# A change to a kernel

A Trainium2 kernel in raw Bass. Each change is traced through the code before it is run; then its result is given, and at the end why.

## The inputs

The reference program's inputs, by name, type and shape:

~~~text
L0_attn_x: float32 [2, 1024, 128]
L0_attn_Wq: float32 [128, 128]
L0_attn_bq: float32 [128]
L0_attn_Wk: float32 [128, 1024]
L0_attn_bk: float32 [1024]
L0_attn_Wv: float32 [128, 1024]
L0_attn_bv: float32 [1024]
L0_attn_Wo: float32 [1024, 128]
L0_attn_bo: float32 [128]
L0_attn_Wc: float32 [8, 64]
L0_ffn_group_centroids: float32 [8, 128]
L0_ffn_expert_centroids: float32 [32, 128]
L0_ffn_bias: float32 [32]
L0_ffn_wg: float32 [32, 128, 256]
L0_ffn_wu: float32 [32, 128, 256]
L0_ffn_wd: float32 [32, 256, 128]
L0_ffn_sg: float32 [128, 256]
L0_ffn_su: float32 [128, 256]
L0_ffn_sd: float32 [256, 128]
~~~

## The kernel

This version passes the check below. Parts that the changes do not touch are left out, as marked.

~~~python
from contextlib import ExitStack
import concourse.bass as bass
from concourse import mybir
F32 = mybir.dt.float32
F32R = mybir.dt.float32r
BF16 = mybir.dt.bfloat16
U32 = mybir.dt.uint32
I32 = mybir.dt.int32
ALU = mybir.AluOpType
ACT = mybir.ActivationFunctionType
AX = mybir.AxisListType
P = 128
B, T, D = 2, 1024, 128
NT = B * T // P
HT = T // P
# ... lines 16 to 18 left out
HID = 256
HC = HID // P
# ... lines 21 to 26 left out
DX = D + 8
X_TOK, X_EXP = D, D + 1
RES = K * B * T
LAYER = 2 * RES
NH, LAT, HD = 16, 64, 8
HG = 4
# ... lines 33 to 39 stand in the diff
LN_PART = {(0, 0): 0, (0, 1): 1, (1, None): 2, (2, 0): 3, (2, 1): 4, (3, None): 5, (4, None): 6, (5, 0): 7, (5, 1): 8}
LN_LAST = ((0, HT - 2), (HT - 2, HT))
C_ID, C_TRI, C_CS, C_ONE, C_I8, C_I32 = 0, 128, 256, 384, 512, 520
C_SQ, C_LQ, C_SK, C_LK, C_S2, C_L2, C_EPS = 552, 553, 554, 555, 556, 557, 558
C_TOK, C_EID, C_K, C_N = 560, 576, 581, 585
ROUTES = [(0, 0, HT // 2), (0, HT // 2, HT), (1, 0, HT), (0, 0, HT), (1, 0, HT - 2), (1, HT - 2, HT)]
# ... lines 46 to 48 left out
TC = 256
NCH = T // TC
VISITS = [(0, g, tuple(range(NCH))) for g in range(NG)] + [(1, g, tuple(range(NCH - 1))) for g in range(NG - 1)] +\
    [(1, NG - 1, tuple(range(NCH)))] + [(1, g, (NCH - 1,)) for g in range(NG - 2, -1, -1)]
STEPS = [(v, c, j, p) for v, (b, g, chunks) in enumerate(VISITS) for c in chunks for j in range(2 * c + 1, -1, -1) for p in range(2)]
UNITS = [(v, c) for v, (b, g, chunks) in enumerate(VISITS) for c in chunks]
FIRST = [min(n for n, s in enumerate(STEPS) if s[0] == v) for v in range(len(VISITS))]
HALF = min(n for n, s in enumerate(STEPS) if VISITS[s[0]][0] == 1)
UNIT_FIRST = [min(n for n, s in enumerate(STEPS) if s[:2] == unit) for unit in UNITS]
UNIT_STEP = [max(n for n, s in enumerate(STEPS) if s[:2] == unit) for unit in UNITS]
UNIT_OF = [UNITS.index(s[:2]) for s in STEPS]
DIAG = [n for n, (v, c, j, p) in enumerate(STEPS) if j >= 2 * c]
U_LAST = len(UNITS) - 1
LOADED = [v for v in range(len(VISITS)) if v < 2 or VISITS[v][:2] != VISITS[v - 2][:2]]
LAG = 3
V_LN1, V_X, V_J, V_ROUTE, V_C = 1, 2, 3, NG, NG + 1
COMB_STEPS = (20, 24, 28, 32)
V_LAST = len(VISITS) - 1
TAIL = len(STEPS) + 1000
# ... lines 68 to 71 left out
SCAT_LAST = list(range(S_COUNT + 3, len(STEPS) + 5))
def steps_of(b):
    return range(HALF) if b == 0 else range(HALF, len(STEPS))
def step_width(n):
    v, c, j, p = STEPS[n]
    return P if j == 2 * c + 1 else TC
def row_items(v):
    items = []
    for U, (vu, c) in enumerate(UNITS):
        if vu == v:
            pieces = [("R", i, k, min(TC, (i + 1) * P - k * TC), hp, (i, k, hp) == (2 * c + 1, c, 1))
# ... lines 83 to 92 left out
    for at, h in ((30, 0), (6, 1)):
        if v == V_X + h:
            items[at:at] = [("J", 1, q, h) for q in range(2)]
# ... lines 96 to 101 left out
N_EARLY = PLAIN.index((0, ("T", 1))) + 1
def row_steps():
    steps, end = [-1] * N_EARLY, 0
    for v, visit in enumerate(VISITS):
        mine = [k for k, (vk, item) in enumerate(PLAIN) if vk == v and k >= N_EARLY]
        last = max(UNIT_FIRST[U] for U, (vu, c) in enumerate(UNITS) if vu == v) - 2
        begin = 0 if v == 0 else max(end, FIRST[v - 1] + 4)
        steps += [begin + i * (last - begin) // len(mine) for i in range(len(mine))]
        end = last
    for U, unit in enumerate(UNITS):
        assert U < 2 or steps[PLAIN.index((unit[0], ("T", U)))] < UNIT_FIRST[U]
    assert steps == sorted(steps)
    return steps
ROWS = sorted([(step, 0, k, *PLAIN[k]) for k, step in enumerate(row_steps())] +
              [(step, 1, k, V_LAST, item) for k, (step, item) in enumerate(EXTRA)])
ROW_STEP = [row[0] for row in ROWS]
ROW_ITEMS = [row[3:] for row in ROWS]
ROW_NUMBER = {item if item[0] != "R" else (v, item): k for k, (v, item) in enumerate(ROW_ITEMS)}
LAST_ROWS = [k for k, step in enumerate(ROW_STEP) if step == TAIL]
def rows_at(step):
    return [k for k, s in enumerate(ROW_STEP) if s == step]
EVAC, RECIP, SCALE_AT, DRAIN = LAG + 1, LAG + 5, LAG + 10, 16
def units_at(step, delay, b):
    return [U for U, s in enumerate(UNIT_STEP) if s + delay == step and VISITS[UNITS[U][0]][0] == b]
LAST = [(0, 1), (1, 3), (3, 6), (6, 8)]
# ... lines 127 to 134 stand in the diff
    xbuf = nc.dram_tensor("xbuf", [SLOTS, DX], F32).ap()
    ybuf = nc.dram_tensor("ybuf", [RES, D], F32).ap()
    qkbuf = nc.dram_tensor("qkbuf", [B, 2, NH, RW, T], F32).ap()
    x_t = x.rearrange("b (n p) d -> p (b n) d", p=P)
    out_t = out.rearrange("b (n p) d -> p (b n) d", p=P)
    with ExitStack() as ctx:
        def sb(name, shape, dt=F32):
            return ctx.enter_context(nc.sbuf_tensor(name, shape, dt))
        def sem(name):
            return ctx.enter_context(nc.semaphore(name))
        PS = ctx.enter_context(nc.psum_tensor("PS", [P, 8, 512], F32))
        def flat(b0, n):
            return PS[:, b0:b0 + n, :].rearrange("p b n -> p (b n)")
        cst = sb("cst", [P, C_N])
        identb = sb("identb", [P, P], BF16)
        trib = sb("trib", [P, P], BF16)
        onesb = sb("onesb", [P, P], BF16)
        causS = sb("causS", [P, P], BF16)
# ... lines 153 to 187 left out
        sdw = sb("sdw", [P, HC, D])
        yg = sb("yg", [P, HT, K, D])
        wv_in = sb("wv_in", [P, NH * LAT])
# ... lines 191 to 195 left out
        Kz = [sb(f"Kz{i}", [P, HG, T], F32R) for i in range(2)]
        mxp = sb("mxp", [P, HT, NCH, HG])
        mxm = sb("mxm", [P, HT, HG])
        M = sb("M", [P, HT, HG, RW])
        pT = sb("pT", [P, 4, 512])
        wq = sb("wq", [P, NH * HD])
        wk = sb("wk", [P, NH * HD])
        qkb = sb("qkb", [P, 2])
        stage = [[sb(f"stage{i}{a}", [P, 512], F32R) for a in range(2)] for i in range(2)]
        den = [sb(f"den{i}", [P, TC]) for i in range(2)]
        rden = [sb(f"rden{i}", [P, 2, TC]) for i in range(2)]
        wcw = pT[:, 0, 0:2 * P - 2 * HD]
        wcT = wcw[:, P - 2 * HD:P].rearrange("p (a d) -> p a d", a=2)
        wq_in = pT[:, 2, 0:P]
        bq2 = pT[0:2, 2, P:2 * P]
# ... lines 211 to 217 stand in the diff
                v = area[:, at:at + shape]
                views.append(v.rearrange(pattern, **sizes) if pattern else v)
                at += shape
# ... lines 221 to 230 stand in the diff
        hp = area_o[:, 2 * HC * 512:2 * HC * 512 + HC * PAIR].rearrange("p (c n) -> p c n", c=HC)
        xeT0, xeT1 = parts(area_o, 4 * HC * 512, *[(PAIR, None, None)] * 2)
        xeT = [xeT0, xeT1]
        rows = (PAIR, "p (t d) -> p t d", dict(d=D))
        xrows = (PT * DX, "p (t d) -> p t d", dict(d=DX))
        yo0, yo1 = parts(area_o, 4 * HC * 512 + 2 * PAIR, rows, rows)
        yo = [yo0, yo1]
        yh, = parts(area_o, 0, (HT * K * D, "p (t k d) -> p t k d", dict(t=HT, k=K)))
        wkT, = parts(area_o, 0, (NH * LAT, None, None))
        wide = (2 * HID, "p (a n) -> p a n", dict(a=2))
        deep = (2 * HC * D, "p (a c n) -> p a c n", dict(a=2, c=HC))
        wgt0, wgt1, wut0, wut1, wdt0, wdt1, xe0, xe1 = parts(
            area_v, 0, wide, wide, wide, wide, deep, deep, xrows, xrows)
# ... lines 244 to 295 left out
        gath = [sem(f"gath{t}") for t in range(HT)]
        gath_h = [sem(f"gath_h{q}") for q in range(len(LAST))]
        term = sem("term")
        total = sem("total")
        last_x = sem("last_x")
# ... lines 301 to 307 stand in the diff
        qk_out = [sem(f"qk_out{j}") for j in range(2)]
        qk_in = [sem(f"qk_in{j}") for j in range(2)]
        qk_const = sem("qk_const")
        qk_half = sem("qk_half")
        m_ready = sem("m_ready")
        st_ready = sem("st_ready")
        exp_done = sem("exp_done")
        pv_done = sem("pv_done")
        den_ready = sem("den_ready")
        y_free = sem("y_free")
# ... lines 318 to 321 left out
        last_norm = sem("last_norm")
# ... lines 323 to 325 left out
        ident = cst[:, C_ID:C_ID + P]
# ... lines 327 to 329 left out
        def _(sp):
# ... lines 331 to 333 left out
            sp.dma_start(cst[:], consts).then_inc(s_const, 16)
# ... lines 335 to 340 left out
            zt = Kz[0][:].rearrange("p h t -> p (h t)").bitcast(F32)
# ... lines 342 to 352 left out
            for a in range(2):
                sp.dma_start(wcT[a * LAT:(a + 1) * LAT, a, :], WcT).then_inc(s_w, 16)
# ... lines 355 to 359 left out
            for k in range(2):
                sp.dma_start(yb_flat[:, k * HG * T:(k + 1) * HG * T], zt).then_inc(s_filly, 16)
            for b in range(B):
                sp.dma_start(qkbuf[b, 0, :, 0:R0, :], Kz[0][:, 1, :].bitcast(F32)).then_inc(qk_const, 16)
                sp.dma_start(qkbuf[b, 1, :, 2:R0, :], Kz[0][0:(R0 - 2) * NH, 1, :].bitcast(F32)).then_inc(qk_const, 16)
                sp.dma_start(qkbuf[b, 1, :, 0:2, :],
                             rden[0][0:4 * NH].rearrange("p a t -> p (a t)")).then_inc(qk_const, 16)
# ... lines 367 to 406 left out
            def projected(k):
                _, b, q, half = ROW_ITEMS[k][1]
                n = 4 * b + 2 * half + q
                cols = slice(512 * half, 512 * half + 512)
                high, low = stage[n % 2]
                sp.wait_ge(row_done, k + 1)
                for r, part in enumerate((high, high, low) if q == 0 else (high, low, high)):
                    sp.dma_start(qkbuf[b, q, :, R0 + HD * r:R0 + HD * r + HD, cols], part[:].bitcast(F32))\
                        .then_inc(qk_out[n % 2], 16)
            def visit_in(v, cols, arrived):
                b, g, chunks = VISITS[v]
                heads = qkbuf[b, :, HG * g:HG * g + HG, :, cols]
                sp.dma_start(Qx[v % 2][:, cols].bitcast(F32), heads[0].rearrange("h r t -> (h r) t")).then_inc(arrived, 16)
                for hh in range(HG):
                    sp.dma_start(Kz[v % 2][RW * hh:RW * hh + RW, hh, cols].bitcast(F32), heads[1, hh]).then_inc(arrived, 16)
            def spread_sums(U):
# ... lines 423 to 425 left out
                for hh in range(HG):
                    for a in range(2):
                        first = LAT * (hh % 2) + RW * a
                        sp.dma_start(rden[U % 2][first:first + RW, hh // 2, :], den[U % 2][RW * hh:RW * hh + RW, :])\
                            .then_inc(rep_done[U % 2], 16)
            for h in range(2):
# ... lines 432 to 440 left out
                visit_in(0, slice(512 * h, 512 * h + 512), (qk_half, qk_in[0])[h])
            visit_in(1, slice(0, T), qk_in[1])
            for step in range(len(STEPS) + DRAIN):
                for b in range(B):
                    for U in units_at(step, RECIP + 2, b):
                        if U < U_LAST:
                            spread_sums(U)
                for k in rows_at(step):
                    if ROW_ITEMS[k][1][0] == "J":
                        projected(k)
                if step in FIRST[1:-1] and FIRST.index(step) + 1 in LOADED:
                    v = FIRST.index(step) + 1
                    if v == NG:
                        for j in range(2):
                            sp.wait_ge(qk_out[j], 16 * 6 * 2)
                    sp.wait_ge(st_ready, step)
                    visit_in(v, slice(0, T), qk_in[v % 2])
            sp.wait_ge(pv_done, len(STEPS))
            expert_pairs(1)
            for q, (t0, t1) in enumerate(LAST):
# ... lines 461 to 472 left out
        def _(pool):
            def zero_k(k, done):
                nc.gpsimd.memset(Kz[k][:].rearrange("p h t -> p (h t)").bitcast(F32), 0.0).then_inc(done, 1)
# ... lines 476 to 481 left out
            def scatter_one(L, H, t, k):
                for f, route in enumerate(ROUTES):
# ... lines 484 to 488 left out
            def heads(b):
                for N in steps_of(b):
                    for U in units_at(N, SCALE_AT, b):
                        if U < U_LAST:
                            scale(U)
                    scatter_some(N)
                for step in range(steps_of(b)[-1] + 1, steps_of(b)[-1] + 1 + DRAIN):
                    for U in units_at(step, SCALE_AT, b):
                        if U < U_LAST:
                            scale(U)
                    scatter_some(step)
            def scatter_some(step):
                for H, steps in enumerate((SCAT_STEPS, SCAT_LAST)):
                    if step in steps:
                        tk = steps.index(step)
# ... lines 504 to 510 stand in the diff
            def results(L):
                pool.wait_ge(s_filly, 32)
                if L:
                    pool.wait_ge(comb, NT)
                with pool.Fori(0, NPAIR // 2) as it:
                    for j in range(2):
                        for a, tiles in enumerate(((0, 1), (2, 3, 4))):
                            pool.wait_ge(y_sb, it * 4 + (2 * NPAIR * L + 2 * j + a + 3))
                            pool.sem_inc(y_begun, 1)
                            for t in tiles:
                                pool.indirect_dma_start(
                                    ybuf[:, :], bass.IndirectOffsetOnAxis(ap=yidx[:, j, t:t + 1], axis=0),
                                    yo[j][:, t, :], None, bounds_check=RES - 1, oob_is_err=False).then_inc(y_out[j], 16)
            scatter(0, 0, 0, HT)
# ... lines 525 to 531 stand in the diff
                scatter_one(1, 1, tk // K, tk % K)
            results(1)
        @block.scalar
        def _(act):
            act.wait_ge(s_const, 16)
            n_tables = [0]
            def load_table(function):
                nc.scalar.activation(table[:, n_tables[0]:n_tables[0] + 1], cst[0:1, C_ONE:C_ONE + 1], function)
                n_tables[0] += 1
            def ln_std_dev(r, part=None):
                a, b = LN_FIRST[part] if r in (0, 2) else LN_LAST[part] if r == 5 else (0, HT)
                if not part or r == 5:
                    load_table(ACT.Sqrt)
                act.wait_ge(ln_stat, LN_PART[r, part] + 1)
                nc.scalar.activation(std[:, a:b], mv[:, a:b, 1], ACT.Sqrt, bias=cst[:, C_EPS:C_EPS + 1])
# ... lines 547 to 550 left out
            def ln_scaled(r, H, halves=(0, 1)):
                for q in halves:
                    act.wait_ge(xnT_ps, 2 * LN_TURN[r] + q + 1)
                    nc.scalar.activation(xnT[:, H * T + 512 * q:H * T + 512 * q + 512], PS[:, q, :], ACT.Copy)\
                        .then_inc(xnT_ready, 1)
            def gates(f):
                H, a, b = ROUTES[f]
                load_table(ACT.Exp)
                act.wait_ge(gd_ready, f + 1)
                nc.scalar.activation(ge[:, H, a:b], gd[:, H, a:b], ACT.Exp).then_inc(ge_ready, 1)
# ... lines 561 to 564 left out
            def silu_rows(L, q):
                for c in range(HC):
# ... lines 567 to 586 left out
            def turned(L, it, j):
                act.wait_ge(xeT_ps, it * 2 + (NPAIR * L + j + 1))
                nc.scalar.activation(xeT[j][:], flat(0, 2)[:, 0:PAIR], ACT.Copy).then_inc(xeT_sb, 1)
            def pair(L, it, j):
                for a in range(2):
                    for c in range(HC):
# ... lines 593 to 596 left out
                    turned(L, it + j, 1 - j)
            def high_part(k):
                _, b, q, half = ROW_ITEMS[k][1]
                n = 4 * b + 2 * half + q
                act.wait_ge(row_ps, k + 1)
# ... lines 602 to 629 stand in the diff
                for j in tiles:
                    if b and j == 2:
                        ln_std_dev(4)
# ... lines 633 to 641 stand in the diff
                        ln_std_dev(3)
                    for k in rows_at(N):
                        if ROW_ITEMS[k][1][0] == "J":
                            high_part(k)
                    if N == FIRST[V_ROUTE] + 1:
                        gates(L1)
                    if N == S_ROWS:
                        ln_std_dev(5, 0)
                    if N == S_GATE:
                        gates(4)
# ... lines 652 to 659 stand in the diff
            for H in range(2):
                if H:
                    ln_std_dev(1)
                else:
                    ln_std_dev(0, 0)
# ... lines 665 to 678 left out
            load_table(ACT.Exp)
# ... lines 680 to 685 left out
            for t in range(LAST_PE + 1):
                if t < LAST_PE:
                    if t in dict(LAST):
                        act.wait_ge(gath_h[[t0 for t0, t1 in LAST].index(t)], 16)
                    for k in range(K):
                        ins = nc.scalar.activation(yh[:, t, k, :], yh[:, t, k, :], ACT.Copy,
                                                   scale=gate[:, 1, t * K + k:t * K + k + 1])
                    ins.then_inc(term, 1)
                if t:
                    act.wait_ge(total, t)
                    nc.scalar.activation(xs[:, HT + t - 1, :], PS[:, (t - 1) % 4, 0:D], ACT.Copy).then_inc(last_x, 1)
        @block.vector
        def _(dve):
# ... lines 699 to 703 left out
            tt, ts, stt = nc.vector.tensor_tensor, nc.vector.tensor_scalar, nc.vector.scalar_tensor_tensor
# ... lines 705 to 714 left out
            nc.vector.memset(den[0][:], 0.0).then_inc(y_ps, 2)
            nc.vector.memset(gsum[:], 0.0)
            link(nc.vector.memset(mxm[:], 0.0))
            def halves():
                dve.wait_ge(s_const, 16)
                nc.vector.tensor_copy(identb[:], ident)
                nc.vector.tensor_copy(trib[:], cst[:, C_TRI:C_TRI + P])
                nc.vector.tensor_copy(onesb[:], cst[:, C_ONE:C_ONE + P])
                link(nc.vector.tensor_copy(causS[:], cst[:, C_CS:C_CS + P]))
                nc.vector.memset(gsum[:], 0.0).then_inc(s_cst, 1)
            def centroid_squares():
                dve.wait_ge(s_cen, 48)
                link(tt(cenn[:], cen[:], cen[:], ALU.mult))
                nc.vector.tensor_reduce(csq[:, 0:1], cenn[:], AX.X, ALU.add).then_inc(s_csq, 1)
            def centroids():
# ... lines 730 to 732 left out
                ts(cenn[:], cen[:], csq[:, 3:4], None, ALU.mult).then_inc(s_cnn, 1)
            def fold():
                dve.wait_ge(s_w, N_W)
                dve.wait_ge(s_wk, 1)
                ts(wq[:], wq_in, SCALE, None, ALU.mult)
                nc.vector.tensor_copy(wk[:], PS[:, 6, 0:P])
                ts(qkb[:, 0:1], PS[:, 7, 2 * P:2 * P + 1], SCALE, None, ALU.mult)
# ... lines 740 to 754 left out
            def ln_spread(r, part, a, b):
# ... lines 756 to 758 left out
            def ln_rows(r, H, part, a, b):
                dve.wait_ge(ln_std, LN_PART[r, part] + 1)
                link(nc.vector.reciprocal(rstd[:, a:b], std[:, a:b]))
                link(tt(rn[:, a:b], dev[:, a:b], rstd[:, a:b], ALU.mult))
# ... lines 763 to 766 left out
                for t in range(a, b):
                    ts(xn[:, H * HT + t, 0:D], xs[:, H * HT + t, :], mv[:, t, 0:1], rstd[:, t:t + 1], ALU.subtract, ALU.mult)\
# ... lines 769 to 783 left out
            def route_scores(f):
# ... lines 785 to 793 left out
                link(tt(gs[:, a:b], sc[:, :, 0:G], rn[:, a:b].unsqueeze(2).broadcast_to([P, n, G]), ALU.mult))
                tt(es[:, a:b], sc[:, :, G:G + E], rn[:, a:b].unsqueeze(2).broadcast_to([P, n, E]), ALU.mult)\
                    .then_inc(sc_read if f <= L1 else row_done, 1)
            def route_groups(f):
# ... lines 798 to 803 left out
                link(tt(es[:, a:b], es[:, a:b], ebb[:].unsqueeze(1).broadcast_to([P, n, E]), ALU.add))
# ... lines 805 to 811 left out
                link(tt(geq[:, a * KG:b * KG], cst[:, C_I8:C_I8 + G].unsqueeze(1).broadcast_to([P, n * KG, G]),
                        idf[:, a:b].rearrange("p t k -> p (t k)").unsqueeze(2).broadcast_to([P, n * KG, G]), ALU.is_equal))
                link(nc.vector.tensor_reduce(gm[:, a:b], geq[:, a * KG:b * KG].rearrange("p (t k) g -> p t g k", k=KG), AX.X, ALU.add))
                ts(pen[:, a:b], gm[:, a:b], 1.0e9, -1.0e9, ALU.mult, ALU.add)
                gmf = gm[:, a:b].rearrange("p t g -> p (t g)").unsqueeze(2).broadcast_to([P, n * G, EG])
                pnf = pen[:, a:b].rearrange("p t g -> p (t g)").unsqueeze(2).broadcast_to([P, n * G, EG])
                mkf = mk[:, a:b].rearrange("p t (g e) -> p (t g) e", e=EG)
                link(tt(mkf, es[:, a:b].rearrange("p t (g e) -> p (t g) e", e=EG), gmf, ALU.mult))
                link(tt(mkf, mkf, pnf, ALU.add))
            def route_experts(f):
# ... lines 822 to 826 left out
                tt(gd[:, H, a:b], v8[:, a:b, 0:K], v8[:, a:b, 0:1].broadcast_to([P, n, K]), ALU.subtract).then_inc(gd_ready, 1)
# ... lines 828 to 831 left out
            def route_hot(f):
                H, a, b = ROUTES[f]
                n = b - a
                link(tt(oh[:, a * K:b * K], cst[:, C_I32:C_I32 + E].unsqueeze(1).broadcast_to([P, n * K, E]),
                        eif[:, a:b].rearrange("p t k -> p (t k)").unsqueeze(2).broadcast_to([P, n * K, E]), ALU.is_equal))
# ... lines 837 to 839 left out
            def route_slots(f, counts=None):
# ... lines 841 to 845 left out
                tt(ge[:, H, a:b], ge[:, H, a:b], gsum[:, a:b].unsqueeze(2).broadcast_to([P, n, K]), ALU.mult)
# ... lines 847 to 850 left out
                link(tt(pc[:, a * K:b * K].rearrange("p (t k) e -> p t k e", k=K), oh[:, a * K:b * K].rearrange("p (t k) e -> p t k e", k=K),
                        cnt.unsqueeze(2).broadcast_to([P, n, K, E]), ALU.mult))
                link(nc.vector.tensor_reduce(pos[:, a * K:b * K], pc[:, a * K:b * K], AX.X, ALU.add))
                ts(over[:, a * K:b * K], pos[:, a * K:b * K], float(CAP), float(SKIP), ALU.is_gt, ALU.mult)
                ts(keep[:, a * K:b * K], pos[:, a * K:b * K], float(CAP), 0.5, ALU.is_le, ALU.mult)
                link(stt(slf[:, a * K:b * K], eif[:, a:b].rearrange("p t k -> p (t k)"), float(CAP), pos[:, a * K:b * K], ALU.mult, ALU.add))
                nc.vector.tensor_copy(xn[:, H * HT + a:H * HT + b, X_EXP:X_EXP + K], eif[:, a:b])
                ts(xn[:, H * HT + a:H * HT + b, X_TOK], cst[:, C_TOK + H * HT + a:C_TOK + H * HT + b],
                   float(LAYER if f >= L1 else 0), None, ALU.add)
                link(tt(gate[:, H, a * K:b * K], ge[:, H, a:b].rearrange("p t k -> p (t k)"), keep[:, a * K:b * K], ALU.mult))
# ... lines 861 to 867 left out
            def hidden_rows(L, q):
                for c in range(HC):
# ... lines 870 to 873 left out
                    tt(hb[q % 2][:, c, :], sil[q % 2][:, c, :], PS[:, 4 + c, :], ALU.mult).then_inc(sh_h, 1)
            def shared_x(L, q):
                dve.wait_ge(sh_y, 4 * L + q + 1)
                xq = xs[:, 4 * q:4 * q + 4, :].rearrange("p t d -> p (t d)")
                stt(xq, PS[:, 6 + q % 2, :], 0.5, xq, ALU.mult, ALU.add).then_inc(sh_x, 1)
            def result_rows(L, it, j):
# ... lines 880 to 882 left out
                tt(hit[:], xe[j][:, :, X_EXP:X_EXP + K], eid[:].unsqueeze(2).broadcast_to([P, PT, K]), ALU.is_equal)\
# ... lines 884 to 886 left out
                tt(hit[:], hit[:], cst[:, C_K:C_K + K].unsqueeze(1).broadcast_to([P, PT, K]), ALU.mult).then_inc(idx_step, 1)
# ... lines 888 to 895 left out
            def experts(L):
                link(nc.vector.tensor_copy(eid[:], cst[:, C_EID:C_EID + PT]))
# ... lines 898 to 900 left out
            def two_pairs(L, it):
                for j in range(2):
                    result_rows(L, it, j)
                    for a in range(2):
                        for c in range(HC):
# ... lines 906 to 908 left out
                            tt(hp[:, c, a * CAP:(a + 1) * CAP], sil[a][:, c, 0:CAP], PS[:, 4 + c, 0:CAP], ALU.mult)\
# ... lines 910 to 925 left out
            def combine_tiles(H, y, tiles, wait_results):
                n, first = len(tiles), n_dve[0] + 1
                for k in range(K):
                    for i, t in enumerate(tiles):
# ... lines 930 to 934 left out
                        ins = stt(xt, y[:, t, k, :], gate[:, H, t * K + k:t * K + k + 1], xt, ALU.mult, ALU.add)
# ... lines 936 to 954 left out
            def max_parts(c):
                two = slice(2 * c, 2 * c + 2)
                link(nc.vector.tensor_reduce(mxm[:, two], mxp[:, two].rearrange("p i c h -> p i h c"), AX.X, ALU.max))
                link(ts(M[:, two, :, 0].bitcast(F32R), mxm[:, two], -1.0, None, ALU.mult))
                stt(M[:, two, :, 1].bitcast(F32R), mxm[:, two], -1.0, M[:, two, :, 0], ALU.mult, ALU.subtract)\
                    .then_inc(m_ready, 1)
            def q_with_max(k):
                v, c = UNITS[ROW_ITEMS[k][1][1]]
                dve.wait_ge(row_ps, k + 1)
                q = Qx[v % 2][:, c * TC:(c + 1) * TC]
                tt(q, PS[:, k % 2, 0:TC], q.bitcast(F32), ALU.add).then_inc(row_done, 1)
# ... lines 966 to 969 left out
            def row_item(k):
                Gi, item = ROW_ITEMS[k]
                if item[0] == "J":
                    low_part(k)
                elif item[0] == "R":
                    row_max(Gi, k)
                elif item[0] == "T":
                    q_with_max(k)
                elif item[0] == "X":
                    ln1_half(k)
                elif item[0] == "O":
                    dve.wait_ge(row_ps, k + 1)
                    xt = xs[:, HT + item[1], :]
                    tt(xt, PS[:, k % 2, 0:D], xt, ALU.add).then_inc(row_done, 1)
                elif item[0] == "Y":
                    dve.wait_ge(row_ps, k + 1)
                    dve.wait_ge(v_ps, 2 * HT)
                    nc.vector.tensor_copy(xnT[:, T + item[1] * P:T + item[2] * P], PS[:, k % 2, 0:(item[2] - item[1]) * P]).then_inc(row_done, 1)
                elif item[0] == "S":
                    route_scores(item[1])
                else:
                    f = item[1]
                    H, a, b = ROUTES[f]
                    dve.wait_ge(row_ps, k + 1)
# ... lines 994 to 1000 stand in the diff
                    ins.then_inc(rec_ready, 1)
            def inverses(step, b):
                for half in range(2):
                    for U in units_at(step, RECIP + half, b):
                        invert(U, half)
            def heads(b):
                for N in steps_of(b):
# ... lines 1008 to 1010 left out
                    for k in rows_at(N):
                        row_item(k)
# ... lines 1013 to 1017 left out
                    for at, step in ((S_GROUP, route_groups), (S_EXP, route_experts), (S_HOT, route_hot)):
                        if N == at:
# ... lines 1020 to 1022 left out
                for step in range(steps_of(b)[-1] + 1, steps_of(b)[-1] + 1 + DRAIN):
                    inverses(step, b)
            def last_stats(part):
                dve.wait_ge(row_done, ROW_NUMBER["O", LN_LAST[part][1] - 1] + 1)
                ln_stats(1, *LN_LAST[part])
                ln_spread(5, part, *LN_LAST[part])
# ... lines 1029 to 1037 stand in the diff
                for k in LAST_ROWS[0:2]:
                    row_item(k)
                last_stats(1)
                ln_rows(5, 1, 1, *LN_LAST[1])
                for k in LAST_ROWS[2:4]:
                    row_item(k)
# ... lines 1044 to 1046 left out
                row_item(LAST_ROWS[4])
# ... lines 1048 to 1057 left out
            def add_x(b, i):
                dve.wait_ge(wo_ps, HT * b + i + 1)
                xt = xs[:, HT * b + i, :]
                tt(xt, PS[:, 2 + i % 2, 0:D], xt, ALU.add).then_inc(wo_x, 1)
# ... lines 1062 to 1079 left out
            for k in range(2):
                row_item(k)
            dve.wait_ge(comb, HT)
            ln_half(1)
            for k in range(2, N_EARLY):
                row_item(k)
# ... lines 1086 to 1096 left out
        def _(pe):
            mm = nc.tensor.matmul
# ... lines 1099 to 1107 left out
            def scores(f, r):
                H, a, b = ROUTES[f]
                pe.wait_ge(xnT_ready, 2 * LN_TURN[r] + (1 if b < HT else 2))
                for t in range(a, b):
                    c0 = (H * HT + t) * P
                    ins = mm(PS[:, score_bank(f), t * (G + E):(t + 1) * (G + E)], xnT[:, c0:c0 + P], cenT[:], start=True, stop=True)
                ins.then_inc(sc_ready, 1)
            def counts(f, bank=None):
# ... lines 1116 to 1119 left out
                for j in range(t1 - 1):
# ... lines 1121 to 1123 left out
                    mm(cols(a, t1).rearrange("p (t e) -> p t e", e=E), onesb[:],
                       sel[:, j:j + 1, :].broadcast_to([P, t1 - a, E]), start=(j == 0), stop=False, skip_group_check=True)
                mm(cols(t0, t1), trib[:], sel[:, t0:t1, :].rearrange("p t e -> p (t e)"), start=False, stop=True,
                   skip_group_check=True).then_inc(cum_ready if bank is None else row_ps, 1)
# ... lines 1128 to 1133 left out
            def down_rows(L, q):
# ... lines 1135 to 1137 left out
                for c in range(HC):
                    for t in range(4):
                        ins = mm(PS[:, 6 + q % 2, t * D:(t + 1) * D], hb[q % 2][:, c, t * P:(t + 1) * P], sdw[:, c, :],
                                 start=(c == 0 and t == 0), stop=(c == HC - 1), skip_group_check=True)
                ins.then_inc(sh_y, 1)
            def gate_up_rows(L, q):
                for c in range(HC):
                    n = 8 * L + 2 * q + c
                    if q:
                        pe.wait_ge(sh_h, n - 1)
                    rhs = xnT[:, 512 * q:512 * q + 512]
                    mm(PS[:, 2 + c, :], sgw[:, c * P:(c + 1) * P], rhs, start=True, stop=True)
                    mm(PS[:, 4 + c, :], suw[:, c * P:(c + 1) * P], rhs, start=True, stop=True).then_inc(sh_gu, 1)
# ... lines 1151 to 1157 stand in the diff
                out_early(two[0])
                replicate()
                pe.wait_ge(row_done, two[1] - 1)
                out_early(two[1])
                pe.wait_ge(last_norm, 1)
                for k in two:
                    out_late(k)
                gate_up_rows(1, 1)
                for k in LAST_ROWS[2:4]:
                    row_item(k)
                down_rows(1, 0)
                row_item(LAST_ROWS[4])
                gate_up_rows(1, 2)
                down_rows(1, 1)
                gate_up_rows(1, 3)
                down_rows(1, 2)
# ... lines 1174 to 1184 stand in the diff
            def experts(L):
                pe.wait_ge(sh_x, 4 * L + 4)
                turn(L, 0, 0)
                with pe.Fori(0, NPAIR // 2 - 1) as it:
                    for j in range(2):
# ... lines 1190 to 1192 left out
            def turn(L, it, j):
                pe.wait_ge(x_in[j], it * 16 + (16 * NPAIR // 2 * L + 16))
                for t in range(PT):
                    ins = nc.tensor.transpose(flat(0, 2)[:, t * P:(t + 1) * P], xe[j][:, t, 0:D], ident)
# ... lines 1197 to 1213 left out
            def gate_up(L, it, j, a):
                rhs = xeT[j][:, a * CAP:(a + 1) * CAP]
                for c in range(HC):
                    pe.wait_ge(h_ready, it * 8 + (4 * NPAIR * L + 4 * j + 2 * a + c + 1))
                    mm(PS[:, 2 + c, 0:CAP], wgt[j][:, a, c * P:(c + 1) * P], rhs, start=True, stop=True)
                    mm(PS[:, 4 + c, 0:CAP], wut[j][:, a, c * P:(c + 1) * P], rhs, start=True, stop=True)\
                        .then_inc(gu_ready, 1)
            def down(L, it, j, a, t):
                first = t == 2 * a
                bank, slot = 6 + a, t - 2 * a
                for c in range(HC):
# ... lines 1225 to 1228 left out
                    ins = mm(PS[:, bank, slot * D:(slot + 1) * D], hp[:, c, t * P:(t + 1) * P], wdt[j][:, a, c, :],
                             start=(first and c == 0), stop=(c == HC - 1), skip_group_check=True)
                return ins
            def value_half(b, j, c):
                if j >= 2 and c == 0:
                    pe.wait_ge(v_a, HT * b + j - 1)
                ins = mm(PS[:, 4 + 2 * (j % 2) + c, :], xnT[:, (HT * b + j) * P:(HT * b + j + 1) * P],
# ... lines 1236 to 1241 left out
            def row_item(k):
                Gi, item = ROW_ITEMS[k]
                if k >= 2:
                    pe.wait_ge(row_done, k - 1)
                if item[0] == "J":
                    project(k, *item[1:])
                elif item[0] == "R":
                    row_scores(k, Gi, *item[1:])
                elif item[0] == "T":
                    max_rows(k, item[1])
                elif item[0] == "X":
                    for t in range(4):
                        tile = 4 * item[1] + t
                        pe.wait_ge(xn_ready, HT * 3 + tile + 1)
                        ins = nc.tensor.transpose(PS[:, k % 2, t * P:(t + 1) * P], xn[:, HT + tile, 0:D], ident)
                    ins.then_inc(row_ps, 1)
                elif item[0] == "O":
                    out_row(PS[:, k % 2, 0:D], 1, item[1]).then_inc(row_ps, 1)
                elif item[0] == "Y":
                    for t in range(item[1], item[2]):
                        pe.wait_ge(xn_ready, HT * 5 + t + 1)
                        ins = nc.tensor.transpose(PS[:, k % 2, (t - item[1]) * P:(t - item[1] + 1) * P], xn[:, HT + t, 0:D], ident)
                    ins.then_inc(row_ps, 1)
                elif item[0] == "S":
                    H, a, b = ROUTES[item[1]]
                    pe.wait_ge(row_done, max(n for it, n in ROW_NUMBER.items() if it[0] == "Y" and it[2] <= b) + 1)
                    for t in range(a, b):
                        c0 = (H * HT + t) * P
                        ins = mm(PS[:, k % 2, t * (G + E):(t + 1) * (G + E)], xnT[:, c0:c0 + P], cenT[:], start=True, stop=True)
                    ins.then_inc(row_ps, 1)
                else:
                    counts(item[1], k % 2)
            def project(k, b, q, half):
                if b:
                    pe.wait_ge(row_done, ROW_NUMBER[("X", 1)] + 1)
                mm(PS[:, k % 2, :], (wq, wk)[q][:], xnT[:, b * T + 512 * half:b * T + 512 * half + 512],
                   start=True, stop=True).then_inc(row_ps, 1)
            def row_scores(k, v, i, c, w, hp, last):
                if v == 0 and i < HT // 2:
                    pe.wait_ge(qk_half, 16 * (HG + 1))
                else:
                    pe.wait_ge(qk_in[v % 2], 16 * (HG + 1) * loads(v))
                diag = c == i // 2
                for hh in range(2):
                    ins = mm(PS[:, k % 2, hh * w:(hh + 1) * w], Qx[v % 2][:, i * P:(i + 1) * P],
                             Kz[v % 2][:, 2 * hp + hh, TC * c:TC * c + w], start=(hh == 0), stop=not diag, skip_group_check=True)
                if diag:
                    ins = mm(PS[:, k % 2, 0:2 * w].rearrange("p (h w) -> p h w", h=2)[:, :, w - P:w], identb[:],
                             causS[:].unsqueeze(1).broadcast_to([P, 2, P]), start=False, stop=True, skip_group_check=True)
# ... lines 1291 to 1295 left out
                    ins = nc.tensor.transpose(PS[:, k % 2, a * P:(a + 1) * P], M[:, 2 * c + a].rearrange("p h r -> p (h r)"), ident)
                ins.then_inc(row_ps, 1)
            def s_cols(N):
                v, c, j, p = STEPS[N]
                w = step_width(N)
                t1 = (c + 1) * TC
                if N in UNIT_FIRST:
                    pe.wait_ge(row_done, ROW_NUMBER[("T", UNIT_OF[N])] + 1)
# ... lines 1304 to 1337 stand in the diff
                    out_proj(b, i)
                pe.wait_ge(wo_x, HT * (b + 1))
            def out_proj(b, i):
                n = HT * b + i
                if i >= 2:
                    pe.wait_ge(wo_x, n - 1)
                out_row(PS[:, 2 + i % 2, 0:D], b, i).then_inc(wo_ps, 1)
            def out_early(k):
                _, i = ROW_ITEMS[k][1]
                o = PS[:, k % 2, 0:D]
                mm(o, cst[0:1, C_ONE:C_ONE + P], brow[:], start=True, stop=False)
                for c in range(2, 8):
                    mm(o, yT[:, c, i * P:(i + 1) * P], wo_in[:, c, :], start=False, stop=False)
            def out_late(k):
                _, i = ROW_ITEMS[k][1]
                for c in range(2):
                    ins = mm(PS[:, k % 2, 0:D], yT[:, c, i * P:(i + 1) * P], wo_in[:, c, :], start=False, stop=(c == 1))
                ins.then_inc(row_ps, 1)
            def out_row(o, b, i):
                pe.wait_ge(norm_done, max(U for U, (v, c) in enumerate(UNITS) if VISITS[v][0] == b and c == i // 2) + 1)
                mm(o, cst[0:1, C_ONE:C_ONE + P], brow[:], start=True, stop=False)
                for c in range(8):
                    ins = mm(o, yT[:, c, i * P:(i + 1) * P], wo_in[:, c, :], start=False, stop=(c == 7))
# ... lines 1361 to 1381 left out
            for c in range(8):
                mm(PS[:, 6, c * 2 * HD:(c + 1) * 2 * HD], wkT[:, c * P:(c + 1) * P], wc2, start=True, stop=True)
            mm(PS[:, 7, 2 * P:2 * P + 1], bq2[0:1, :], cst[0:1, C_ONE:C_ONE + 1], start=True, stop=True)
            for c in range(8):
                mm(PS[:, 7, 2 * P + 1:2 * P + 2], wcw[:, P - 2 * HD - 2 * HD * c:2 * P - 2 * HD - 2 * HD * c], bk2[:, c, 0:1],
                   start=(c == 0), stop=(c == 7))
            mm(PS[0:1, 7, P:2 * P], cst[0:1, C_ONE:C_ONE + 1], bor, start=True, stop=False)
            for c in range(8):
                ins = mm(PS[0:1, 7, P:2 * P], bvc[:, c:c + 1], wo_in[:, c, :], start=False, stop=(c == 7))
# ... lines 1391 to 1394 left out
            for h in range(2):
                ln_half(2, 0, h)
                pe.wait_ge(xnT_ready, 5 + h)
                for k in range(2 * h, 2 * h + 2):
                    row_item(k)
                if h == 0:
                    for j in range(HT // 2):
                        value_tile(0, j)
            for i, k in enumerate(range(4, N_EARLY)):
                row_item(k)
# ... lines 1405 to 1414 stand in the diff
                    ln(4, 0)
                if j == 6:
                    scores(L1, 4)
                value_tile(1, j)
            pe.wait_ge(v_a, 2 * HT)
# ... lines 1420 to 1423 left out
            for t in range(LAST_PE):
# ... lines 1425 to 1427 left out
                mm(o, ident, xs[:, HT + t, :], start=True, stop=False)
                pe.wait_ge(term, t + 1)
                for k in range(K):
                    ins = mm(o, ident, yh[:, t, k, :], start=False, stop=(k == K - 1))
# ... lines 1432 to 1435 left out
def shape_constants():
# ... lines 1437 to 1444 left out
    r = np.arange(P) % RW
# ... lines 1446 to 1455 left out
    c[:, C_ONE:C_ONE + P] = 1.0
    return c
def layouts(inputs):
    import numpy as np
    a = {n: np.asarray(inputs[n]) for n in _INS[1:10]}
    pairs = NH * LAT // P
# ... lines 1462 to 1486 left out
~~~

## The check

Each version is built for the chip and then run in the instruction-level simulator with its race detector on. The run must end, and the outputs must be finite and agree with the reference within bounds. A version can fail by a data race, a semaphore race, a deadlock, NaN or inf, wrong values, a read of memory that it has not written, or a refusal by the build. The simulator fills memory that was never written with NaN and refuses most reads of bytes that still belong to an earlier tile. The race detector takes semaphore waits and drains, with what follows from them, as order. Queue order serves between TensorE's matmuls and transposes, except in the row-tile case below; on another engine it does not order a compute instruction's write after an earlier compute instruction's read, whatever the distance. It also counts as data races, when nothing orders them, two engines on one PSUM bank and 32-partition quadrant, reads included; two matmuls from different row tiles of one tiling mode into one bank and quadrant; and two Pool instructions in which different Q7 cores both read or both write the same 16 partitions, the cores being counted from each operand's start partition. A wait on an engine's compute instruction covers its earlier compute instructions. Most reads of SBUF or PSUM bytes last written under another tensor's name are refused, padding included.

## Change 1, to the kernel above

~~~diff
--- before.py
+++ after.py
@@ -33,7 +33,6 @@
 NG = NH // HG
 RW = 32
 R0 = RW - 3 * HD
-VP = 3 * LAT
 SCALE = 1.0 / 8.0
 NEG = -1.0e30
 LN_FIRST = ((0, HT // 2), (HT // 2, HT))
@@ -127,8 +126,12 @@
 LAST_PE = 6
 def loads(v):
     return sum(u <= v and u % 2 == v % 2 for u in LOADED)
-def pv_bank(U, a):
-    return 4 + 2 * (U % 2) + a
+def pv_bank(U):
+    return 5 + 2 * (U % 2)
+def den_bank(U):
+    return 4 + 2 * (U % 2)
+def s_bank(N):
+    return 2 + N % 2
 def score_bank(f):
     return {1: 4, 3: 2, 5: 4}.get(f, 6)
 def program(nc, x, Wq, bq, WkT, bk, Wv, bv, Wo, bo, WcT, gcen, ecen, ebias, wg, wu, wd, sg, su, sd, consts, out):
@@ -211,7 +214,7 @@
         bor = pT[0:1, 2, 2 * P:3 * P]
         cen, cenn = [pT[0:G + E, 3, k * P:(k + 1) * P] for k in range(2)]
         area_o = sb("area_o", [P, HT * NH * LAT])
-        area_v = sb("area_v", [P, HT * NH // 2 * VP])
+        area_v = sb("area_v", [P, 12 * HC * 512])
         def parts(area, first, *shapes):
             views, at = [], first
             for shape, pattern, sizes in shapes:
@@ -221,10 +224,7 @@
             assert at <= area.shape[1]
             return views
         yT = area_o[:].rearrange("p (c t) -> p c t", c=NH // 2)
-        vs = area_v[:].rearrange("p (j c k l) -> p j c k l", j=HT, c=NH // 2, k=3)
-        def value_and_ones(j, h):
-            at = (j * NH // 2 + h // 2) * VP + h % 2 * LAT
-            return area_v[:, at:at + P]
+        vs = area_v[:, 0:HT * NH * LAT].rearrange("p (j n) -> p j n", j=HT)
         half = ("p (c n) -> p c n", dict(c=HC))
         sil0, sil1, hb0, hb1 = parts(area_v, 8 * HC * 512, *[(HC * 512, *half)] * 4)
         sil, hb = [sil0, sil1], [hb0, hb1]
@@ -301,7 +301,6 @@
         comb = sem("comb")
         v_ps = sem("v_ps")
         v_a = sem("v_a")
-        v_ones = sem("v_ones")
         row_ps = sem("row_ps")
         row_done = sem("row_done")
         high_ready = sem("high_ready")
@@ -504,7 +503,7 @@
                         scatter_one(1, H, tk // K, tk % K)
             def scale(U):
                 g, c = VISITS[UNITS[U][0]][1], UNITS[U][1]
-                pool.wait_ge(y_free, 2 * (U + 1))
+                pool.wait_ge(y_free, U + 1)
                 pool.wait_ge(rep_done[U % 2], 16 * 2 * HG * (U // 2 + 1))
                 y = yT[:, 2 * g:2 * g + 2, c * TC:(c + 1) * TC]
                 nc.gpsimd.tensor_tensor(y, y, rden[U % 2][:], ALU.mult).then_inc(norm_done, 1)
@@ -525,7 +524,6 @@
             scatter(0, 1, 0, HT)
             zero_k(1, s_zero1)
             results(0)
-            nc.gpsimd.memset(vs[:, :, :, 1, :], 1.0).then_inc(v_ones, 1)
             for b in range(B):
                 heads(b)
             for tk in range(len(SCAT_LAST), K * HT):
@@ -602,28 +600,20 @@
                 if n >= 2:
                     act.wait_ge(qk_out[n % 2], 16 * 3 * (n // 2))
                 nc.scalar.activation(stage[n % 2][0][:], PS[:, k % 2, :], ACT.Identity, bias=qkb[:, q:q + 1]).then_inc(high_ready, 1)
-            def sums(U, p):
+            def sums_out(U):
                 act.wait_ge(pv_done, UNIT_STEP[U] + 1)
                 if U >= 2:
                     act.wait_ge(rep_done[U % 2], 16 * 2 * HG * (U // 2))
-                for a in range(2):
-                    hh = 2 * p + a
-                    ins = nc.scalar.activation(den[U % 2][RW * hh:RW * hh + RW, :],
-                                               PS[LAT * (1 - a):LAT * (1 - a) + RW, pv_bank(U, a), TC * p:TC * p + TC], ACT.Copy)
-                ins.then_inc(den_ready, 1)
-            def latents(U, a):
+                nc.scalar.activation(den[U % 2][:], PS[:, den_bank(U), 0:TC], ACT.Copy).then_inc(den_ready, 1)
+            def latents(U):
                 g, c = VISITS[UNITS[U][0]][1], UNITS[U][1]
                 act.wait_ge(pv_done, UNIT_STEP[U] + 1)
-                lanes = slice(LAT * a, LAT * a + LAT)
-                nc.scalar.activation(yT[lanes, 2 * g:2 * g + 2, c * TC:(c + 1) * TC],
-                                     PS[lanes, pv_bank(U, a), :].rearrange("p (c t) -> p c t", c=2), ACT.Copy).then_inc(y_free, 1)
+                nc.scalar.activation(yT[:, 2 * g:2 * g + 2, c * TC:(c + 1) * TC],
+                                     PS[:, pv_bank(U), :].rearrange("p (c t) -> p c t", c=2), ACT.Copy).then_inc(y_free, 1)
             def unit_out(step, b):
-                for part in range(4):
+                for part, evacuate in enumerate((sums_out, latents)):
                     for U in units_at(step, EVAC + part, b):
-                        if part < 2:
-                            sums(U, part)
-                        else:
-                            latents(U, part - 2)
+                        evacuate(U)
             def values(b, tiles):
                 if b:
                     act.wait_ge(wo_ps, HT)
@@ -633,9 +623,7 @@
                     if b and j == 4:
                         ln_scaled(4, 0)
                     act.wait_ge(v_ps, HT * b + j + 1)
-                    nc.scalar.activation(vs[:, j, :, 0:3:2, :],
-                                         flat(4 + 2 * (j % 2), 2).rearrange("p (c k l) -> p c k l", k=2, l=LAT),
-                                         ACT.Copy).then_inc(v_a, 1)
+                    nc.scalar.activation(vs[:, j, :], flat(4 + 2 * (j % 2), 2), ACT.Copy).then_inc(v_a, 1)
             def heads(b):
                 for N in steps_of(b):
                     if N == FIRST[V_LN1]:
@@ -652,8 +640,8 @@
                     w = 2 * step_width(N)
                     act.wait_ge(st_ready, N + 1)
                     if N >= 4:
-                        act.wait_ge(pv_done, N - 3)
-                    nc.scalar.activation(pT[:, N % 4, 0:w], PS[:, 2 + N % 2, 0:w], ACT.Exp).then_inc(exp_done, 1)
+                        act.wait_ge(pv_done, N // 2 * 2 - 2)
+                    nc.scalar.activation(pT[:, N % 4, 0:w], PS[:, s_bank(N), 0:w], ACT.Exp).then_inc(exp_done, 1)
                     unit_out(N, b)
                 for step in range(steps_of(b)[-1] + 1, steps_of(b)[-1] + 1 + DRAIN):
                     unit_out(step, b)
@@ -994,7 +982,7 @@
                     route_slots(f, PS[:, k % 2, (H * HT + a) * E:(H * HT + b) * E])
                     nc.vector.memset(gsum[:, a:b], 0.0).then_inc(row_done, 1)
             def invert(U, half):
-                dve.wait_ge(den_ready, 2 * U + 2)
+                dve.wait_ge(den_ready, U + 1)
                 part = den[U % 2][:, P * half:P * half + P]
                 ins = nc.vector.reciprocal(part, part)
                 if half:
@@ -1029,9 +1017,9 @@
             def last_norms():
                 g, c = VISITS[UNITS[U_LAST][0]][1], UNITS[U_LAST][1]
                 dve.wait_ge(rep_ps, 1)
-                dve.wait_ge(y_free, 2 * (U_LAST + 1))
+                dve.wait_ge(y_free, U_LAST + 1)
                 y = yT[:, 2 * g:2 * g + 2, c * TC:(c + 1) * TC]
-                tt(y, y, PS[:, pv_bank(U_LAST, 0), :].rearrange("p (c t) -> p c t", c=2), ALU.mult).then_inc(last_norm, 1)
+                tt(y, y, PS[:, pv_bank(U_LAST), :].rearrange("p (c t) -> p c t", c=2), ALU.mult).then_inc(last_norm, 1)
             def last_part():
                 last_norms()
                 hidden_rows(1, 0)
@@ -1151,7 +1139,7 @@
             def last_part():
                 two = LAST_ROWS[0:2]
                 pe.wait_ge(exp_done, len(STEPS))
-                pe.wait_ge(y_free, 2 * U_LAST)
+                pe.wait_ge(y_free, U_LAST)
                 gate_up_rows(1, 0)
                 pe.wait_ge(row_done, two[0] - 1)
                 pe.wait_ge(norm_done, U_LAST)
@@ -1174,11 +1162,11 @@
                 down_rows(1, 3)
             def replicate():
                 pe.wait_ge(rec_ready, U_LAST + 1)
-                pe.wait_ge(y_free, 2 * (U_LAST + 1))
+                pe.wait_ge(y_free, U_LAST + 1)
                 for p in range(2):
                     for a in range(2):
                         row = RW * (2 * p + a)
-                        ins = mm(PS[LAT * a:LAT * a + LAT, pv_bank(U_LAST, 0), TC * p:TC * p + TC],
+                        ins = mm(PS[LAT * a:LAT * a + LAT, pv_bank(U_LAST), TC * p:TC * p + TC],
                                  ident[:, row:row + 1].broadcast_to([P, LAT]), den[U_LAST % 2][:],
                                  start=(p == 0), stop=True, skip_group_check=True)
                 ins.then_inc(rep_ps, 1)
@@ -1304,34 +1292,52 @@
                 if N >= 2:
                     pe.wait_ge(exp_done, N - 1)
                 for a in range(2):
-                    ins = mm(PS[:, 2 + N % 2, a * w:(a + 1) * w], Kz[v % 2][:, 2 * p + a, j * P:(j + 1) * P],
+                    ins = mm(PS[:, s_bank(N), a * w:(a + 1) * w], Kz[v % 2][:, 2 * p + a, j * P:(j + 1) * P],
                              Qx[v % 2][:, t1 - w:t1], start=(a == 0), stop=N not in DIAG, skip_group_check=True)
-                if N in DIAG:
-                    ins = mm(PS[:, 2 + N % 2, 0:2 * w].rearrange("p (h w) -> p h w", h=2)[:, :, 0:P], causS[:],
-                             identb[:].unsqueeze(1).broadcast_to([P, 2, P]), start=False, stop=True, skip_group_check=True)
-                ins.then_inc(st_ready, 1)
+                if N not in DIAG:
+                    ins.then_inc(st_ready, 1)
+            def s_mask(N):
+                w = step_width(N)
+                mm(PS[:, s_bank(N), 0:2 * w].rearrange("p (h w) -> p h w", h=2)[:, :, 0:P], causS[:],
+                   identb[:].unsqueeze(1).broadcast_to([P, 2, P]), start=False, stop=True, skip_group_check=True).then_inc(st_ready, 1)
             def pv(N):
                 v, c, j, p = STEPS[N]
                 w = step_width(N)
                 U = UNIT_OF[N]
                 if N in UNIT_FIRST and U >= 2:
-                    pe.wait_ge(y_free, 2 * (U - 1))
+                    pe.wait_ge(y_free, U - 1)
                 pe.wait_ge(exp_done, N + 1)
                 for a in range(2):
                     h = VISITS[v][1] * HG + 2 * p + a
-                    ins = mm(PS[:, pv_bank(U, a), (p + 1) * TC - w:(p + 1) * TC], value_and_ones(j, h), pT[:, N % 4, a * w:(a + 1) * w],
-                             start=(N in UNIT_FIRST), stop=(j == 0), skip_group_check=True)
-                ins.then_inc(pv_done, 1)
+                    mm(PS[LAT * a:LAT * a + LAT, pv_bank(U), (p + 1) * TC - w:(p + 1) * TC], vs[:, j, h * LAT:(h + 1) * LAT],
+                       pT[:, N % 4, a * w:(a + 1) * w], start=(N in UNIT_FIRST), stop=(j == 0), skip_group_check=True)
+            def p_sums(N):
+                v, c, j, p = STEPS[N]
+                w = step_width(N)
+                for hh in range(HG):
+                    ins = mm(PS[RW * hh:RW * hh + RW, den_bank(UNIT_OF[N]), TC - w:TC], cst[:, C_ONE:C_ONE + RW],
+                             pT[:, (N - 1 + hh // 2) % 4, hh % 2 * w:(hh % 2 + 1) * w],
+                             start=(N - 1 in UNIT_FIRST), stop=(j == 0), skip_group_check=True)
+                ins.then_inc(pv_done, 2)
             def heads(b):
                 steps = steps_of(b)
-                for N in steps:
-                    s_cols(N)
-                    if N - LAG in steps:
-                        pv(N - LAG)
-                    for k in rows_at(N):
-                        row_item(k)
-                for N in steps[-LAG:]:
-                    pv(N)
+                for N in steps[::2]:
+                    two = (N, N + 1)
+                    for n in two:
+                        s_cols(n)
+                    if N in DIAG:
+                        for n in two:
+                            s_mask(n)
+                    for n in two:
+                        for k in rows_at(n):
+                            row_item(k)
+                    if N > steps[0]:
+                        two_pv(N - 2)
+                two_pv(steps[-2])
+            def two_pv(N):
+                pv(N)
+                pv(N + 1)
+                p_sums(N + 1)
             def out_rows(b):
                 pe.wait_ge(exp_done, steps_of(b)[-1] + 1)
                 for i in range(HT):
@@ -1405,10 +1411,9 @@
                 if i < HT:
                     value_half(0, HT // 2 + i // 2, i % 2)
             pe.wait_ge(v_a, HT)
-            pe.wait_ge(v_ones, 1)
             heads(0)
             out_rows(0)
-            pe.wait_ge(y_free, 2 * NCH * NG)
+            pe.wait_ge(y_free, NCH * NG)
             pe.wait_ge(row_done, sum(s < HALF for s in ROW_STEP))
             for j in range(HT):
                 if j == 4:
~~~

### Trace

1. Hunks in order.
- `VP` goes. `pv_bank(U)` becomes 5/7, `den_bank(U)` 4/6 and `s_bank(N)` 2/3.
- `area_v`'s size is written anew. `vs` becomes `[P, j, 1024]` at its start, and the ones columns, their Pool memset and `v_ones` go.
- `scale` waits `y_free` U+1. `sums`/`latents` (four ACT copies) become `sums_out`/`latents` (two).
- The values copy is one flat copy. Exp waits `N // 2 * 2 - 2`.
- `invert`, `last_norms`, `last_part`, `replicate` and the wait before batch 1 get new counts and banks.
- `s_cols` loses its mask to `s_mask`. `pv` writes 64-partition halves of one bank, `p_sums` is new, and `heads` runs steps in pairs.

2. `area_v` size. Before: HT*NH//2*VP = 8*8*192 = 12288 floats. Now: 12*2*512 = 12288, so no growth. `vs` takes 0..8191. `sil`/`hb` start at 8*HC*512 = 8192 and end at 8192+4*1024 = 12288, so the assert in `parts` holds exactly and `vs` no longer overlaps them.

3. Who writes `vs`? ACT copies `flat(4 + 2 * (j % 2), 2)`, 1024 columns, into `vs[:, j, :]`. The old `(c k l)` split with h = 2c+k gives the same column h*64+l, so `vs[:, j, h * LAT:(h + 1) * LAT]` is head h. Every byte is written before `pe.wait_ge(v_a, HT)`. Nothing needs the removed ones any more.

4. Did `pe.wait_ge(v_ones, 1)` protect anything else? It covered Pool's earlier instructions, `results(0)` among them, whose DMAs read `yo` inside `area_o`, later overwritten as `yT`. A memset's completion never covered those DMAs' data. The printed chain runs through `dve.wait_ge(comb, HT)`, then `ln_half(1)`, whose results feed later rows. The waits inside the gathers are left out. Zeroing of `Kz` has its own `s_zero1`. No printed access loses its order.

5. PV flags. Unit 0 (c=0) has steps (j,p) = (1,0),(1,1),(0,0),(0,1). Step 0: w=128, columns 128:256 of bank 5, start=True. The a=0 matmul clears bits in quadrants 0-1, a=1 in quadrants 2-3. The Trainium skill's PSUM page says a start clears the bank only on the quadrants written, so neither disturbs the other. Step 1 writes 384:512 with start False onto clear bits: overwrite. Step 2, w=256, writes 0:256: 0:128 overwrites, 128:256 adds. Step 3 does the same for 256:512. All 512 columns are finished.

6. `p_sums(1)`: hh=0,1 read slot (0)%4, hh=2,3 slot 1, halves hh%2. Outputs are partitions 32*hh, columns 128:256 of bank 4, with start True once per quadrant since N-1=0 is a unit start. `p_sums(3)` uses slots 2,3, columns 0:256, start False. Lhs is `cst[:, C_ONE:C_ONE + RW]`, 32 fp32 columns of ones over 128 rows; rhs is fp32. M=32 at partitions 0/32/64/96 is a legal column tile, and all share the full row span, so no two row tiles meet. Rows 32*hh to 32*hh+31 hold head hh's sum: `spread_sums` copies all 32 of them and `replicate` picks row 32*hh.

7. Is a `pT` slot overwritten too early? Exp(4) writes slot 0 and waits 2; `pv_done` reaches 2 only at the end of `p_sums(1)`, after pv(0) and pv(1). Exp(5) waits 2, slot 1 free. Exp(6) and exp(7) wait 4, after `p_sums(3)`. For the last pair the form is the same. Since every j has two p, pairs start on even N, HALF included. All `UNIT_STEP[U] + 1` values are even, so jumps of 2 meet them, and the total equals `len(STEPS)` for SP's wait.

8. S banks. `s_cols(N)` waits exp_done N-1, i.e. exp(N-2), the previous reader of its bank. In a diagonal pair the order is s_cols(N), s_cols(N+1), s_mask(N), s_mask(N+1). The start in the other bank does not touch bank N's bits, so the mask adds. `j >= 2*c` is equal for both p, so each step increments `st_ready` exactly once, in order.

9. Could the pairing deadlock? s_cols(N+1) waits exp(N-1), which precedes everything ACT does at N, including `high_part`. exp(N) needs s_mask(N), which is queued behind s_cols(N+1) only, and exp(N) needs the pair N-4, issued in loop N-2. pv(N-2) now follows rows N+1. Do rows N+1 need it? ACT before exp(N+1) can be at `unit_out` of units with S+4 <= N, thus needing pair ending N-4 or earlier. DVE inverses trail by 8 steps. `T` rows have step < UNIT_FIRST, so an even start finds them already issued. The exact steps of the "O" rows are left out; they depend on `norm_done`, which SCALE_AT places 13 steps after a unit. No cycle on the printed lines.

10. Bank reuse between units. pv of U>=2 waits y_free U-1, so latents(U-2) is done; sums_out(U-2) comes earlier on ACT, so both banks of that parity are free. Tightest case: four-step units, where pv(S+5) is issued in loop S+7 and ACT reaches latents at S+5 needing only pair S. It closes. A reader of banks 4/5 works against writes of 6/7: no shared bank.

11. `den` reuse: `sums_out` keeps the `rep_done` wait of 16*8*(U//2), and one increment per unit matches `den_ready >= U + 1`. The copy reads [128, 256], all written by step 6. `latents` maps column (p,t) to pair 2g+p, lane 64a: head 4g+2p+a, correct.

12. The tail. Units: 16 + 9 + 4 + 3 = 32, U_LAST=31, banks 6 and 7. `gate_up_rows(1, 0)` writes 2..5 after exp_done and y_free >= 31, so unit 30's copies from 4/5 are over. `replicate` writes bank 7 after y_free 32; DVE reads bank 7 after `rep_ps`. `down_rows(1, 0)` in bank 6 follows y_free 32, which covers sums_out(31); `down_rows(1, 1)` in bank 7 follows `last_norm`. Batch 1's values wait y_free 16 = all of batch 0's units.

13. SP's `visit_in` at FIRST[v-1] waits only st_ready, and rows now trail s_cols in the pair. Rows of visit v-2 end at least two steps before its last unit begins, itself at least four steps long, so they are ahead of that st_ready on PE.

14. Weighing: sizes, bits, slots, counts and bank reuse all close. The riskiest new access is `p_sums` reading two slots that exp rewrites, closed by `pv_done, N // 2 * 2 - 2` with `then_inc(pv_done, 2)` at the pair's end. What remains is unseen lines with a stale `y_free` or `pv_done` count. The forecast is a pass.

Verdict before the run: it passes the check (chance of passing: 84 in 100).

### Result

The version passed the check. It also gave the right result on a Trainium2 chip.

## Why change 1 passed

A near version failed with a data race:

~~~text
PsumBankConflict: PSUM bank conflict (core 0): Activation READ(PS) and the earlier PE WRITE(PS) both use PSUM bank 6, partitions 0-31, and nothing orders them: the earlier instruction is PE instruction #669 and engine Activation is only synchronized with PE instructions through #659.
Prior Instruction I-5864 :  PE Matmult out=[dt.float32@PS_set+3456:[[4096, 32], [1, 128]]] in=[dt.float32@pT_set:[[2048, 128], [1, 128]], dt.float32@cst_set+384:[[585, 128], [1, 32]]] start_tensor_calc=True stop_tensor_calc=False tile_size=(128, 32) tile_position=(0, 0) 
[cut]
~~~

From that version to this one:

~~~diff
--- before.py
+++ after.py
@@ -34,5 +34,4 @@
 RW = 32
 R0 = RW - 3 * HD
-B_DEN = 6
 SCALE = 1.0 / 8.0
 NEG = -1.0e30
@@ -130,6 +129,8 @@
 def pv_bank(U):
     return 5 + 2 * (U % 2)
+def den_bank(U):
+    return 4 + 2 * (U % 2)
 def s_bank(N):
-    return 2 + N % 3
+    return 2 + N % 2
 def score_bank(f):
     return {1: 4, 3: 2, 5: 4}.get(f, 6)
@@ -604,5 +605,5 @@
                 if U >= 2:
                     act.wait_ge(rep_done[U % 2], 16 * 2 * HG * (U // 2))
-                nc.scalar.activation(den[U % 2][:], PS[:, B_DEN, TC * (U % 2):TC * (U % 2) + TC], ACT.Copy).then_inc(den_ready, 1)
+                nc.scalar.activation(den[U % 2][:], PS[:, den_bank(U), 0:TC], ACT.Copy).then_inc(den_ready, 1)
             def latents(U):
                 g, c = VISITS[UNITS[U][0]][1], UNITS[U][1]
@@ -1289,6 +1290,6 @@
                 if N in UNIT_FIRST:
                     pe.wait_ge(row_done, ROW_NUMBER[("T", UNIT_OF[N])] + 1)
-                if N >= 3:
-                    pe.wait_ge(exp_done, N - 2)
+                if N >= 2:
+                    pe.wait_ge(exp_done, N - 1)
                 for a in range(2):
                     ins = mm(PS[:, s_bank(N), a * w:(a + 1) * w], Kz[v % 2][:, 2 * p + a, j * P:(j + 1) * P],
@@ -1314,7 +1315,6 @@
                 v, c, j, p = STEPS[N]
                 w = step_width(N)
-                end = TC * (UNIT_OF[N] % 2) + TC
                 for hh in range(HG):
-                    ins = mm(PS[RW * hh:RW * hh + RW, B_DEN, end - w:end], cst[:, C_ONE:C_ONE + RW],
+                    ins = mm(PS[RW * hh:RW * hh + RW, den_bank(UNIT_OF[N]), TC - w:TC], cst[:, C_ONE:C_ONE + RW],
                              pT[:, (N - 1 + hh // 2) % 4, hh % 2 * w:(hh % 2 + 1) * w],
                              start=(N - 1 in UNIT_FIRST), stop=(j == 0), skip_group_check=True)
~~~

The place most easily broken is the bank holding the softmax sums. The Activation engine copies unit U's sums at `EVAC`, four steps after the unit ends, while TensorE is already summing unit U+1. Here `den_bank(U)` returns `4 + 2 * (U % 2)`, so neighbouring units use banks 4 and 6. Within a batch, the next user of either bank is unit U+2, whose first `pv` runs `pe.wait_ge(y_free, U - 1)` under its own numbering. That count needs `latents` of two units earlier, queued on Activation behind that unit's `sums_out`.

The near version kept every unit in `B_DEN = 6` and alternated only columns. The same wait covers a unit two back, never the neighbour. The named write, at PS+3456 = 6*512 + 384, is `p_sums` with w=128 for an odd unit, hh=0. Slot 0 and `start_tensor_calc=True` fit unit 1, whose first step is 4. The Activation read is likely unit 0's `sums_out`, synchronized only through #659, against #669.

Disjoint columns do not help. The check, the message and the Trainium skill's PSUM page all forbid two engines in one bank and 32-partition quadrant unordered, and the page describes a hardware error. The near version on a chip: not run. The present version passed the simulator and, separately, gave the right result on the chip.

The trace in hindsight. The forecast was right. Step 10 decided it: it tied reuse of both banks of a parity to `y_free` U-1 and placed neighbouring units in 4/5 against 6/7, the separation the near version lacked for its sums. One phrase there is false: "needing only pair S". Activation must first pass exp(S+5), which waits `pv_done` S+3, the pair S+1, S+2; that pair is issued in loop S+3, before loop S+7, so the conclusion stands. Step 1 miscounts: the old `sums` made two copies for each of two p and `latents` made one for each of two a, so six ACT copies in four parts became two copies. Step 13's "waits only st_ready" is false for v == NG, where SP also waits for `qk_out`; the extra wait only adds order. Step 14 called the `pT` slots riskiest, while the near failure was in the sums bank. Step 4 leaned on left-out gather waits and step 9 on left-out "O" rows; for these inputs the pass settles both, along with step 14's doubt about stale counts.

To carry over. When a change gives matmul sums a new PSUM home that another engine copies out late, check which unit the reuse wait covers, and compare by bank and quadrant: alternating columns inside one bank does not separate neighbouring units.
